# A change to a kernel

A Trainium2 kernel in raw Bass. Each change is traced through the code before it is run; then its result is given, and at the end why.

## The inputs

The reference program's inputs, by name, type and shape:

~~~text
x: float32 [6250, 256]
src: int32 [100000]
dst: int32 [100000]
edge_type_16: int32 [100000]
L0_gnn_relvectors: float32 [16, 256]
L0_gnn_w_ih: float32 [768, 256]
L0_gnn_w_hh: float32 [768, 256]
L0_gnn_b_ih: float32 [768]
L0_gnn_b_hh: float32 [768]
L0_ffn_sW1: float32 [256, 256]
L0_ffn_sb1: float32 [256]
L0_ffn_sW2: float32 [256, 128]
L0_ffn_sb2: float32 [128]
L0_ffn_sW3: float32 [128, 256]
L0_ffn_sb3: float32 [256]
L0_ffn_eW1: float32 [4, 256, 128]
L0_ffn_eb1: float32 [4, 128]
L0_ffn_eW2: float32 [4, 128, 64]
L0_ffn_eb2: float32 [4, 64]
L0_ffn_eW3: float32 [4, 64, 256]
L0_ffn_eb3: float32 [4, 256]
L0_ffn_gW: float32 [256, 4]
L0_ffn_gb: float32 [4]
L1_gnn_W: float32 [256, 256]
L1_gnn_b: float32 [256]
L1_ffn_Wr: float32 [256, 8]
L1_ffn_br: float32 [8]
L1_ffn_ln_g: float32 [8, 256]
L1_ffn_ln_b: float32 [8, 256]
L1_ffn_W1: float32 [8, 256, 1024]
L1_ffn_b1: float32 [8, 1024]
L1_ffn_W2: float32 [8, 1024, 256]
L1_ffn_b2: float32 [8, 256]
~~~

## The kernel

This version passes the check below. Parts that the changes do not touch are left out, as marked.

~~~python
from contextlib import ExitStack
import concourse.bass as bass
from concourse import mybir
F32 = mybir.dt.float32
F16 = mybir.dt.float16
FR = mybir.dt.float32r
I32 = mybir.dt.int32
ALU = mybir.AluOpType
ACT = mybir.ActivationFunctionType
AX = mybir.AxisListType.X
ds = bass.ds
P = 128
N = 6250
D = 256
C = D // P
NE = 100000
RELS = 16
NT = (N + P - 1) // P
NPAD = NT * P
GW = 4
GROUPS = NT // GW
SIZES = [1] + [GW] * (GROUPS - 1) + [GW // 2] * 2
LAST = len(SIZES) - 1
W = GW * P
EP, EJ = 112, 7
CHUNKS = EP * EJ
U = 4
M = 8
MH = 8
LANDED = 4
BLOCKS = CHUNKS // U
PASS = -(-(BLOCKS + M) // M) * M
SPAN = 1024
KCOLS = (1 + PASS) * U
PARTS = 2
ROW = PARTS * D
TYPES = 32
SCALE = 2048.0
BIG = float(1 << 20)
EPS = 1e-5
H = 1024
HC = H // P
E0 = 4
G_HIGH, G_ONE, G_LOW, G_AGAIN, G_ROWS = 0, 4, 5, 9, 14
E1 = 8
TT = 256
SUB = TT // P
CAP = NPAD + TT
ECOLS = CAP // P
LCOLS = E1 * ECOLS + SUB
NROW = D + E1
TILES_MIN = 3
TURN_CREDIT = 3
CREDIT = 1
LOOP = "the loop's bounds and the edge windows keep it inside"
def program(nc, a, out):
    assert NT == GROUPS * GW + 1 and EP * EJ * P >= NE and BLOCKS % LANDED == 0 and BLOCKS % 2 == 0 and M == MH and PASS % M == 0
    def narrow(value, low, high):
        return nc.s_assert_within(value, low, high, skip_runtime_bounds_check_because=LOOP)
    with ExitStack() as ctx:
        def sem(name):
            return ctx.enter_context(nc.semaphore(name))
        def sb(name, shape, dt, where=None):
            return (where or ctx).enter_context(nc.sbuf_tensor(name, shape, dt))
        bank = [ctx.enter_context(nc.psum_tensor(f"bank{i}", [P, 512], F32)) for i in range(8)]
        free_after = nc.dram_tensor("free_after", (NT, PASS), I32).ap()
        table1 = nc.dram_tensor("table1", (NPAD, PARTS * D), F16).ap()
        table2 = nc.dram_tensor("table2", (NPAD, PARTS * D), F16).ap()
        normal = nc.dram_tensor("normal", (NPAD, NROW), F32).ap()
# ... lines 70 to 79 left out
        to_list = sb("to_list", [P, LCOLS], I32)
        from_list = sb("from_list", [P, LCOLS], I32)
        lists = sb("lists", [1, 3 * E1 + 1], I32)
        ts_idx = sb("ts_idx", [P, GW, E1], F32)
        def x_cols(first, count):
            return x_res[:, ds(first * D, count * D)]
# ... lines 86 to 104 left out
        def settled(eng):
            eng.sem_inc(waits_passed, 1)
        def halves(w):
            return [(half, 2 * half, min(2, w - 2 * half)) for half in range((w + 1) // 2)]
        class Chain:
            def __init__(self, eng, name, per):
                self.eng, self.sem, self.per = eng, sem(name), per
            def begin(self, round_):
                base = round_ * self.per
                self.base, self.n = base if isinstance(base, int) else self.eng.snap(base), 0
            def link(self, instruction):
                self.n += 1
                instruction.then_inc(self.sem, 1)
                self.eng.wait_ge(self.sem, self.base + self.n)
            def end(self):
                assert self.n <= self.per, self.n
                if self.n < self.per:
                    self.eng.sem_inc(self.sem, self.per - self.n)
        def size(g):
            return SIZES[g] if isinstance(g, int) else GW
        def first_tile(g):
            return NT - first_window(g) - size(g) if isinstance(g, int) else g * -GW + (NT - 1)
        def slot_of(g, i):
            return size(g) - 1 - i
        def first_window(g):
            return sum(SIZES[:g]) if isinstance(g, int) else g * GW - (GW - 1)
        def ln_stats(dve, chain, var_ready, std_ready, g, w, w0):
            ln_variance(dve, chain, var_ready, w, w0, stats, mean_var)
            ln_rstd_(dve, chain, std_ready, g, w, stdev, rstd)
        def ln_variance(dve, chain, var_ready, w, w0, stats_, mean_var_):
            settled(dve)
            for i in range(w):
                last = nc.vector.bn_stats(stats_[:, i, :], x_cols(w0 + i, 1))
            chain.link(last)
            settled(dve)
            for i in range(w):
                last = nc.vector.bn_aggr(mean_var_[:, i, :], stats_[:, i, :])
            last.then_inc(var_ready, 1)
        def ln_rstd_(dve, chain, std_ready, g, w, stdev_, rstd_):
            dve.wait_ge(std_ready, g + 1)
            chain.link(nc.vector.reciprocal(rstd_[:, 0:w], stdev_[:, 0:w]))
        def ln_apply(w0, w, out_=None, mean_var_=None, rstd_=None):
            out_, mean_var_, rstd_ = out_ or h4, mean_var_ or mean_var, rstd_ or rstd
            for i in range(w):
                last = nc.vector.tensor_scalar(out_[:, i, :], x_cols(w0 + i, 1), mean_var_[:, i, 0:1],
                                               rstd_[:, i:i + 1], ALU.subtract, ALU.mult)
            return last
        def ln_sqrt(act, var_ready, std_ready, g, w, mean_var_=None, stdev_=None, scaled=False):
            mean_var_, stdev_ = mean_var_ or mean_var, stdev_ or stdev
            act.wait_ge(var_ready, g + 1)
            nc.scalar.activation(stdev_[:, 0:w], mean_var_[:, 0:w, 1], ACT.Sqrt, bias=(eps_scaled if scaled else eps)[:, 0:1],
                                 scale=1.0 / SCALE ** 2 if scaled else 1.0).then_inc(std_ready, 1)
# ... lines 157 to 162 left out
        def layer_buffers(n, where):
            return (sb(f"rows{n}", [P, M * U, ROW], F16, where),
                    sb(f"onehot{n}", [P, MH * U, P], F16, where), sb(f"spare{n}", [P, 1], F32, where),
                    sb(f"stats{n}", [P, GW, 6], F32, where), sb(f"mean_var{n}", [P, GW, 2], F32, where),
                    sb(f"stdev{n}", [P, GW], F32, where), sb(f"rstd{n}", [P, GW], F32, where))
# ... lines 168 to 171 left out
        def wt(name, shape):
            weights[name] = sb(name, shape, F32, layer0)
            return weights[name]
        def split_wt(name, shape):
            return tuple(sb(f"{name}_{half}", shape, FR, layer0) for half in ("high", "low"))
# ... lines 177 to 207 left out
        mirror = sb("mirror", [P, EP], F32, setup)
        coli = sb("coli", [64, 4], I32, setup)
        tables = sb("tables", [1, 8, NT], F32, setup)
        seen_i = sb("seen_i", [1, NT], I32, setup)
        on_pass = sb("on_pass", [64, 2, NT], F32, setup)
        hot_words = onehot[:, :, :].rearrange("p s d -> p (s d)").bitcast(F32)
        upto, upto_i, base_i, free_i = (hot_words[:, k * PASS:(k + 1) * PASS] for k in range(4))
        upto_i, base_i, free_i = (v.bitcast(I32) for v in (upto_i, base_i, free_i))
        at_block = hot_words[:, 4 * PASS:6 * PASS].rearrange("p (k d) -> p k d", d=PASS)
        ring_words = rows[:, :, :].rearrange("p s d -> p (s d)").bitcast(F32)
# ... lines 218 to 226 left out
        def table1_groups(eng, stages):
            with eng.Fori(0, GROUPS // 2) as pair:
                both = [stages(pair * 2 + turn_, GW, turns[turn_]) for turn_ in range(2)]
                for steps in zip(*both):
                    for step in steps:
                        step()
            for step in stages(GROUPS, 1, turns[0]):
                step()
        assert GROUPS % 2 == 0
        edges_clear = sem("edges_clear")
# ... lines 237 to 257 left out
        EDGE_LOADS = 9
        with nc.Block() as block:
            @block.sync
            def _(sp):
# ... lines 262 to 279 left out
                def store(g, w, buffers):
                    part_ = buffers[5]
                    sp.wait_ge(s_lo, TURN_CREDIT + 2 * g + (2 if w > 1 else 1))
                    sp.dma_start(table1[ds(g * W, w * P), :].rearrange("(t p) d -> p t d", p=P),
                                 part_[:, 0:w, :]).then_inc(s_out, 16)
                    sp.wait_ge(s_out, 16 * g + 16)
                    sp.sem_inc(s_left, 1)
                table1_groups(sp, lambda g, w, buffers: [lambda: store(g, w, buffers)])
                sp.wait_ge(free_stored, 16)
            @block.gpsimd
# ... lines 290 to 318 left out
            def _(act):
                n = 0
                def load(dst, src):
                    nonlocal n
                    n += 1
                    act.dma_start(dst, src, allow_slow_non_contiguous=True).then_inc(loads_done, 16)
# ... lines 325 to 346 left out
                load(b_l2[:, 1:3], a["L0_ffn_eb2"].rearrange("(q r) k -> (r k) q", r=2))
                for at in (G_HIGH, G_LOW, G_AGAIN):
                    load(b_l3_raw[at:at + E0, :], a["L0_ffn_eb3"])
                for at in (G_ONE, G_AGAIN + E0):
                    load(b_l3_raw[at:at + 1, :], a["L0_ffn_sb3"].rearrange("(j p) -> j p", j=1))
                load(gb[:, :], a["L0_ffn_gb"].rearrange("(j p) -> j p", j=1).to_broadcast([P, E0]))
                load(br[:, :], a["L1_ffn_br"].rearrange("(j p) -> j p", j=1).to_broadcast([P, E1]))
                weights["loads"] = n
                def stages(g, w, buffers):
                    _, mean_var_, stdev_, _, h4_, part_ = buffers
                    def high():
                        for half, lo, k in halves(w):
                            act.wait_ge(s_h, g + 1)
                            act.wait_ge(s_left, g + CREDIT)
                            nc.scalar.activation(part_[:, lo:lo + k, 0:D], h4_[:, lo:lo + k, :],
                                                 ACT.Copy).then_inc(s_hi, 1)
                    return [lambda: ln_sqrt(act, s_var, s_std, g, w, mean_var_, stdev_, True), high]
                act.wait_ge(consts_ready, 4)
                act.sem_inc(s_lo, TURN_CREDIT)
# ... lines 366 to 381 left out
            def _(dve):
# ... lines 383 to 439 left out
                def scan(values, other, op):
                    step = 1
                    while step < NT:
                        nc.vector.tensor_copy(other[:, 0:step], values[:, 0:step])
                        chain.link(nc.vector.tensor_tensor(other[:, step:NT], values[:, step:NT],
                                                           values[:, 0:NT - step], op))
                        values, other, step = other, values, step * 2
                    return values
                nc.vector.tensor_copy(upto[:, :], upto_i[:, :])
# ... lines 449 to 496 left out
                def columns(first):
                    return ident[0:G_ROWS, first:first + E0].unsqueeze(2).to_broadcast([G_ROWS, E0, 64])
# ... lines 499 to 507 left out
                    def variance():
                        variance_chain.begin(g)
                        ln_variance(dve, variance_chain, s_var, w, g * GW, stats_, mean_var_)
                    def normalise():
                        rstd_chain.begin(g)
                        ln_rstd_(dve, rstd_chain, s_std, g, w, stdev_, rstd_)
                        nc.vector.tensor_copy(ln_mean[:, ds(g * GW, w)], mean_var_[:, 0:w, 0])
                        nc.vector.tensor_scalar(ln_rstd[:, ds(g * GW, w)], rstd_[:, 0:w], 1.0 / SCALE, None, ALU.mult)
                        dve.wait_ge(s_hi, TURN_CREDIT + 2 * g - 2)
                        ln_apply(g * GW, w, h4_, mean_var_, rstd_).then_inc(s_h, 1)
                    def first_rest():
                        dve.wait_ge(s_h, g + 1)
                        for half, lo, k in halves(w):
                            dve.wait_ge(s_hi, TURN_CREDIT + 2 * g + half + 1)
                            nc.vector.tensor_tensor(part_[:, lo:lo + k, D:2 * D], h4_[:, lo:lo + k, :],
                                                    part_[:, lo:lo + k, 0:D], ALU.subtract).then_inc(s_lo, 1)
# ... lines 524 to 599 left out
            def __init__(self, name, table, with_types):
                self.table, self.with_types = table, with_types
                self.landed = [sem(f"{name}_rows_landed{m}") for m in range(LANDED)]
                self.rows_ready = sem(name + "_rows_ready")
                self.frees = sem(name + "_frees")
                self.used = sem(name + "_used")
                self.hot = sem(name + "_onehot_ready")
                self.done = sem(name + "_window_done")
                self.evacuated = sem(name + "_window_evacuated")
        def window_first(eng, t):
            return eng.value_load(windows[0:1, ds(t, 1)], min_val=0, max_val=NT * PASS)
        def ring(eng, n, blocks):
            return narrow(eng.snap((n % blocks) * U), 0, (blocks - 1) * U)
        def pool_chunks(pool, q, run):
            count = pool.value_load(passes[0:1, 0:1], min_val=1, max_val=NT)
            with pool.Fori(0, count) as p:
                pool.dma_start(frees[:, :], free_after[ds(p, 1), :]).then_inc(q.frees, 16)
                pool.wait_ge(q.frees, p * 16 + 16)
                settled(pool)
                def ready(i, blocks):
                    pool.wait_ge(q.landed[i % LANDED],
                                 p * (BLOCKS // LANDED * 16 * U) + (i // LANDED + 1) * (16 * U))
                    pool.sem_inc(q.rows_ready, blocks)
                def free(i):
                    pool.wait_ge(q.used, pool.value_load(frees[0:1, i:i + 1], min_val=1, max_val=NT * (PASS + 1) + MH))
                    settled(pool)
                free(0)
                for i in range(BLOCKS):
                    for s in range(U):
# ... lines 629 to 631 left out
                        nc.gpsimd.indirect_dma_start(
                            out=rows[:, k % (M * U), 0:ROW], out_offset=None, in_=q.table,
                            in_offset=bass.IndirectOffsetOnAxis(srcT[:, k:k + 1], axis=0)).then_inc(q.landed[i % LANDED], 16)
                    if i + 1 < BLOCKS:
                        free(i + 1)
                    if i % run == run - 1 or i == BLOCKS - 1:
                        ready(i, 1 if i < BLOCKS - 1 else 1 + PASS - BLOCKS)
        def dve_onehots(dve, q, t, late):
            if late:
                blocks = dve.value_load(windows[0:1, ds(t + NT, 1)], min_val=1, max_val=PASS + 1)
                with dve.If(blocks > MH):
                    dve_onehots_of(dve, q, t, MH, blocks)
            else:
                dve_onehots_of(dve, q, t, 0, dve.value_load(early[0:1, ds(t, 1)], min_val=1, max_val=MH))
        def dve_onehots_of(dve, q, t, j0, j1):
            before = dve.snap(window_first(dve, t) + t)
            first = narrow(dve.value_load(windows[0:1, ds(t + 2 * NT, 1)]), 0, PASS)
            base = tbase[:, ds(t, 1)]
            def block_onehots(j):
# ... lines 651 to 665 left out
        def summed(t):
            return bank[5 + t % 2]
        counted = bank[7]
        def pe_window(pe, q, t, acc):
            first = window_first(pe, t)
            blocks = pe.value_load(windows[0:1, ds(t + NT, 1)], min_val=1, max_val=PASS + 1)
            ring_rows, hots = (ring_[:, :, :].rearrange("p s d -> p (s d)") for ring_ in (rows, onehot))
            nc.tensor.matmul(acc[:, 0:ROW], zlhs, zrhs[:, 0:ROW], start=True, stop=False, skip_group_check=True)
# ... lines 674 to 695 left out
        def pe_windows(pe, q, g, i, banks):
            t = first_window(g) + i
            only = isinstance(g, int) and g == 0
            if q.with_types and t >= 2:
                pe.wait_ge(q.evacuated, t - 1)
            if not q.with_types and not (isinstance(t, int) and t < GW):
                pe.wait_ge(q.evacuated, t + 1 - GW)
            if not q.with_types and only:
                i = GW - 1
            pe_window(pe, q, t, summed(t) if q.with_types else banks[i])
        def router_buffers(name, where, experts):
            f = {k: sb(f"{name}_{k}", [P, GW, experts], F32, where) for k in ("lg", "ex", "p", "c", "eq1", "eq2", "p2")}
            f.update({k: sb(f"{name}_{k}", [P, GW], F32, where) for k in ("m", "m1", "m2", "i", "s", "w1", "w2", "e")})
            return f
        def router_logits(f, chain, logits, bias, w, experts):
            lg = f["lg"][:, 0:w, 0:experts]
            chain.link(nc.vector.tensor_tensor(lg, logits.rearrange("p (t e) -> p t e", e=experts),
                                               bias[:, :].unsqueeze(1).to_broadcast([P, w, experts]), ALU.add))
            chain.link(nc.vector.tensor_reduce(f["m"][:, 0:w], lg, AX, ALU.max))
            m = f["m"][:, 0:w].unsqueeze(2).to_broadcast([P, w, experts])
            return nc.vector.tensor_tensor(lg, lg, m, ALU.subtract)
        def router_choice(f, chain, w, experts):
            def wide(v):
                return v[:, 0:w].unsqueeze(2).to_broadcast([P, w, experts])
# ... lines 720 to 748 left out
        S = {n: sem("d_" + n) for n in names}
# ... lines 750 to 752 left out
        def per_half(w):
            return 1 if w > 2 else 2
        def pe_d0(pe, g, w):
            pe.wait_ge(S["h4_ready"], g + 1)
            for c in range(C):
                for i in range(w):
                    last = nc.tensor.transpose(bank[c][:, i * P:(i + 1) * P], h4_in[:, i, c * P:(c + 1) * P], ident[:, :])
            last.then_inc(S["hT_ps"], 1)
        def pe_d1(pe, g, w):
# ... lines 762 to 781 left out
            def products(acc, o, terms, begin, end, waits=()):
                steps = [(w_half, m_half, k) for w_, m_ in terms
                         for w_half, m_half in ((w_[0], m_[0]), (w_[1], m_[0]), (w_[0], m_[1])) for k in range(C)]
                for at, (w_half, m_half, k) in enumerate(steps):
                    for where, name in waits:
                        if where == at:
                            pe.wait_ge(S[name], g + 1)
                    last = nc.tensor.matmul(acc, w_half[:, k, o:o + P], m_half[:, k, 0:n],
                                            start=begin and at == 0, stop=end and at == len(steps) - 1)
                return last
            hidden, inputs = (whhT, (t_high, t_low)), (wihT, (red_high, red_low))
# ... lines 793 to 811 left out
        def pe_d2(pe, g, w):
            n = w * P
            pe.wait_ge(S["hnew"], 2 * g + 2)
            for i in range(w):
                for c in range(C):
                    o = (i % 2) * D + c * P
                    last = nc.tensor.transpose(bank[3 + i // 2][:, o:o + P], nT[:, c, i * P:(i + 1) * P], ident[:, :])
            last.then_inc(S["back_ps"], 1)
        def turn(g, w, b0, b1, ready, done, pe):
            pe.wait_ge(S[ready], g + 1)
            for c, b in enumerate((b0, b1)):
                for i in range(w):
                    last = nc.tensor.transpose(bank[b][:, i * P:(i + 1) * P], h4[:, i, c * P:(c + 1) * P], ident[:, :])
            last.then_inc(S[done], 1)
# ... lines 826 to 865 left out
            def l3(half_of, j, weight, begin, end):
                for half, lo, k in halves(w):
                    for i in range(lo, lo + k):
                        last = nc.tensor.matmul(bank[3 + half][:, (i - lo) * D:(i - lo + 1) * D],
                                                half_of[:, j, i * P:(i + 1) * P], weight, start=begin and i == lo,
                                                stop=end, skip_group_check=True)
                    if end:
                        last.then_inc(S["l3_ps"], per_half(w))
# ... lines 874 to 891 left out
        def act_d0(act, g, w):
            n = w * P
            act.wait_ge(S["hT_ps"], g + 1)
            for c in range(C):
                last = nc.scalar.activation(t_high[:, c, 0:n], bank[c][:, 0:n], ACT.Copy)
            last.then_inc(S["hT_high"], 1)
# ... lines 898 to 921 left out
        def act_d2(act, g, w):
            ln_sqrt(act, S["x1_var"], S["x1_std"], g, w)
        def act_turned(act, g, w, b0, b1, done_ps, done_sb):
            act.wait_ge(S[done_ps], g + 1)
            for c, b in enumerate((b0, b1)):
                last = nc.scalar.activation(t0[:, c, 0:w * P], bank[b][:, 0:w * P], ACT.Copy)
            last.then_inc(S[done_sb], 1)
# ... lines 929 to 959 left out
        def act_d5(act, g, w):
            act.wait_ge(S["table2_out"], 16 * g + 16)
            act.wait_ge(S["h2_ready"], g + 1)
            for half, lo, k in halves(w):
                nc.scalar.activation(part[:, lo:lo + k, 0:D], h4[:, lo:lo + k, :],
                                     ACT.Copy).then_inc(S["hi_done"], per_half(w))
            act.wait_ge(S["lo_done"], CREDIT + 2 * g + 2)
            act.dma_start(table2[ds(first_tile(g) * P, w * P), :].rearrange("(t p) d -> p t d", p=P),
                          part[:, 0:w, :]).then_inc(S["table2_out"], 16)
        def normalised(dve, g, w):
            dve.wait_ge(S["hT_ps"], g)
            for i in range(w):
                t = first_tile(g) + i
                last = nc.vector.tensor_scalar(h4_in[:, i, :], x_cols(t, 1), ln_mean[:, ds(t, 1)], ln_rstd[:, ds(t, 1)],
                                               ALU.subtract, ALU.mult)
            last.then_inc(S["h4_ready"], 1)
        def dve_low(dve, g, w, low, high, b0, b1, high_name, low_name):
            dve.wait_ge(S[high_name], g + 1)
            for c, b in enumerate((b0, b1)):
                last = nc.vector.tensor_tensor(low[:, c, 0:w * P], bank[b][:, 0:w * P], high[:, c, 0:w * P].bitcast(F32),
                                               ALU.subtract)
            last.then_inc(S[low_name], 1)
# ... lines 982 to 1043 left out
            def a2_rest(j):
                dve.wait_ge(S["l2_act"], 6 * g + 4 + j)
                nc.vector.tensor_tensor(a2_low[:, j, 0:w * P], a2T[:, j, 0:w * P], a2_high[:, j, 0:w * P].bitcast(F32),
                                        ALU.subtract).then_inc(S["gated"], 1)
# ... lines 1048 to 1066 left out
        def dve_d5(dve, chain, g, w):
            for half, lo, k in halves(w):
                dve.wait_ge(S["hi_done"], CREDIT + 2 * g + half + 1)
                nc.vector.tensor_tensor(part[:, lo:lo + k, D:2 * D], h4[:, lo:lo + k, :],
                                        part[:, lo:lo + k, 0:D], ALU.subtract).then_inc(S["lo_done"], per_half(w))
        def act_emptied1(act, g, i):
            if i != 2:
                act_empty(act, g, i)
# ... lines 1075 to 1085 left out
        def evacuate1(dve, g, i):
            if i != 2:
                dve_empty(dve, g, i)
        def dve_empty(dve, g, i):
            t = first_window(g) + i
            dve.wait_ge(q1.done, t + 1)
            dve.wait_ge(S["high_out"], t + 1)
            nc.vector.tensor_tensor(red4[:, slot_of(g, i), :], red4[:, slot_of(g, i), :], summed(t)[:, D:ROW],
                                    ALU.add).then_inc(q1.evacuated, 1)
        def nothing(g, w):
            return None
# ... lines 1097 to 1136 left out
        with nc.Block() as block:
            @block.gpsimd
            def _(pool):
                pool_chunks(pool, q1, 2)
            @block.tensor
            def _(pe):
                pe.sem_inc(q1.used, MH)
                run_graph(lambda g, i: pe_windows(pe, q1, g, i, None),
                          [lambda g, w, f=f: f(pe, g, w) for f in (pe_d1, pe_d2, pe_d3, pe_d4)] + [nothing], pe)
            @block.scalar
            def _(act):
                act.sem_inc(S["hi_done"], CREDIT)
                act.sem_inc(S["lo_done"], CREDIT)
                act.dma_start(spare[:, 0:1], zeros[:, 0:1], allow_slow_non_contiguous=True).then_inc(S["table2_out"], 16)
                run_graph(lambda g, i: act_emptied1(act, g, i),
                          [lambda g, w, f=f: f(act, g, w) for f in (act_d1, act_d2, act_d3, act_d4, act_d5)], act)
                act.wait_ge(S["table2_out"], 16 * (LAST + 2))
            @block.vector
            def _(dve):
                chain = Chain(dve, "layer0_chain", 64)
                for at in (G_ONE, G_AGAIN + E0):
                    nc.vector.memset(gate_rows[:, :, at:at + 1].bitcast(F32), 1.0)
                normalised(dve, 0, 1)
                run_graph(dve_gather(dve, q1, evacuate1),
                          [lambda g, w, f=f: f(dve, chain, g, w) for f in (dve_d1, dve_d2, dve_d3, dve_d4, dve_d5)], dve)
        layer0.close()
        ffn = ctx.enter_context(ExitStack())
        W1 = sb("W1", [P, C, H], F32, ffn)
        W2 = sb("W2", [P, HC, D], F32, ffn)
        W1_high, W1_low = ([sb(f"W1_{n}0", [P, C, H], FR, ffn)] for n in ("high", "low"))
        W2_high, W2_low = ([sb(f"W2_{n}0", [P, HC, D], FR, ffn)] for n in ("high", "low"))
        b2 = [sb(f"b2_{b}", [P, D], F32, ffn) for b in range(2)]
        b1 = [sb(f"b1_{b}", [P, HC], F32, ffn) for b in range(2)]
        lng = [sb(f"lng_{b}", [P, 2 * C], F32, ffn) for b in range(2)]
        names = ("raw_loaded small_loaded first_raw_loaded first_small_loaded high_ready weights_ready xs_loaded xs_turned share_taken rows_known xe_high "
                 "xe_ready g1_ps gelu_done hid_high hid_ready y_ps y_ready y_out expert_done out_begun base_loaded base_summed rows_kept").split()
        X = {n: sem("x_" + n) for n in names}
        SMALL = 4
        def expert_loads(b, e):
            raw = ((W1[:, :, :], a["L1_ffn_W1"][ds(e, 1), :, :].rearrange("a (c p) h -> p (a c) h", p=P)),
                   (W2[:, :, :], a["L1_ffn_W2"][ds(e, 1), :, :].rearrange("a (c p) h -> p (a c) h", p=P)))
            small = ((b1[b][:, :], a["L1_ffn_b1"][ds(e, 1), :].rearrange("a (c p) -> p (a c)", p=P)),
                     (b2[b][:, :], a["L1_ffn_b2"][ds(e, 1), :].to_broadcast([P, D])),
                     (lng[b][:, 0:C], a["L1_ffn_ln_g"][ds(e, 1), :].rearrange("a (c p) -> p (a c)", p=P)),
                     (lng[b][:, C:2 * C], a["L1_ffn_ln_b"][ds(e, 1), :].rearrange("a (c p) -> p (a c)", p=P)))
            assert len(small) == SMALL
            return raw, small
        def first_expert(e):
            return "first_" if isinstance(e, int) and e == 0 else ""
        def load_raw(eng, e):
            for dst, src in expert_loads(0, e)[0]:
                eng.dma_start(dst, src, allow_slow_non_contiguous=True).then_inc(X[first_expert(e) + "raw_loaded"], 16)
        def load_small(eng, b, e):
            for dst, src in expert_loads(b, e)[1]:
                eng.dma_start(dst, src, allow_slow_non_contiguous=True).then_inc(X[first_expert(e) + "small_loaded"], 16)
        def small_loaded(eng, e):
            eng.wait_ge(X["first_small_loaded"], 16 * SMALL)
            if not first_expert(e):
                eng.wait_ge(X["small_loaded"], e * (16 * SMALL))
        def act_split(act, b, e):
            act.wait_ge(X[first_expert(e) + "raw_loaded"], e * 32 if not first_expert(e) else 32)
            nc.scalar.activation(W1_high[b][:, :, :], W1[:, :, :], ACT.Copy).then_inc(X["high_ready"], 1)
            nc.scalar.activation(W2_high[b][:, :, :], W2[:, :, :], ACT.Copy).then_inc(X["high_ready"], 1)
        def dve_split_first(dve, b, e):
            dve.wait_ge(X["high_ready"], e * 2 + 1)
            nc.vector.tensor_tensor(W1_low[b][:, :, :], W1[:, :, :], W1_high[b][:, :, :].bitcast(F32),
                                    ALU.subtract).then_inc(X["weights_ready"], 1)
        def dve_split_second(dve, b, e):
            dve.wait_ge(X["high_ready"], e * 2 + 2)
            nc.vector.tensor_tensor(W2_low[b][:, :, :], W2[:, :, :], W2_high[b][:, :, :].bitcast(F32),
                                    ALU.subtract).then_inc(X["weights_ready"], 1)
# ... lines 1208 to 1220 left out
        pos_f = sb("pos_f", [P, GW, 2], F32, layer1)
        pos = sb("pos", [P, 2 * GW], I32, layer1)
        high = sb("high", [P, 2 * GW], I32, layer1)
        high_f = sb("high_f", [P, 2 * GW], F32, layer1)
        low_f = sb("low_f", [P, 2 * GW], F32, layer1)
# ... lines 1226 to 1234 left out
        R = {n: sem("r_" + n) for n in names}
# ... lines 1236 to 1265 left out
        def pe_e2(pe, g, w):
            flat = chosen[:, 0:w, :].rearrange("p t e -> p (t e)")
            pe.wait_ge(R["chosen_ready"], g + 1)
            nc.tensor.matmul(bank[2][:, W // 4:W // 4 + w * E1], ustrict[:, :], flat, start=True, stop=True)
            nc.tensor.matmul(bank[2][:, W // 2:W // 2 + w * E1], ones[:, :], flat, start=True, stop=True).then_inc(R["rank_ps"], 1)
        def pe_e3(pe, g, w):
            first, last_ = isinstance(g, int) and g == 0, isinstance(g, int) and g == LAST
            for k in range(2 * w):
                pe.wait_ge(R["lists_hot"], first_window(g) * 2 + k + 1)
                nc.tensor.matmul(bank[3][:, 0:LCOLS - SUB], lowhot[:, k, :], highhot[:, k, :],
                                 start=first and k == 0, stop=last_ and k == 2 * w - 1,
                                 skip_group_check=True).then_inc(R["listed"], 1)
        def act_e0(act, g, w):
            act.wait_ge(R["sumsT_ps"], g + 1)
            for c in range(C):
                last = nc.scalar.activation(sumsT[:, c, 0:w * P], bank[c][:, 0:w * P], ACT.Copy)
            last.then_inc(R["sumsT_sb"], 1)
            ln_sqrt(act, R["var"], R["std"], g, w)
        def act_e1(act, g, w):
            n = w * P
            act.wait_ge(R["xnT_ps"], g + 1)
            for c in range(C):
                last = nc.scalar.activation(xnT[:, c, 0:n], bank[c][:, 0:n], ACT.Copy)
            last.then_inc(R["xnT_sb"], 1)
            act.wait_ge(R["lg_ready"], g + 1)
            nc.scalar.activation(f1["ex"][:, 0:w, :], f1["lg"][:, 0:w, :], ACT.Exp).then_inc(R["ex_ready"], 1)
        def act_e3(act, g, w):
            act.wait_ge(R["xn_ready"], g + 1)
            act.wait_ge(R["gates_ready"], g + 1)
            act.dma_start(normal[ds(first_tile(g) * P, w * P), :].rearrange("(t p) d -> p t d", p=P),
                          xn[:, 0:w, :]).then_inc(R["xn_out"], 16)
# ... lines 1297 to 1366 left out
        def evacuate2(dve, g, i):
            t = first_window(g) + i
            acc = BANKS2[i] if not (isinstance(t, int) and t == 0) else BANKS2[GW - 1]
            dve.wait_ge(q2.done, t + 1)
            dve.wait_ge(R["high_out"], t + 1)
            nc.vector.tensor_tensor(sums4[:, slot_of(g, i), :], sums4[:, slot_of(g, i), :], acc[:, D:ROW],
                                    ALU.add).then_inc(q2.evacuated, 1)
        def act_high_out(act, g, i):
            t = first_window(g) + i
            acc = BANKS2[i] if not (isinstance(t, int) and t == 0) else BANKS2[GW - 1]
            act.wait_ge(q2.done, t + 1)
            if not (isinstance(g, int) and g == 0):
                act.wait_ge(R["sumsT_ps"], g)
            nc.scalar.activation(sums4[:, slot_of(g, i), :], acc[:, 0:D], ACT.Copy).then_inc(R["high_out"], 1)
        with nc.Block() as block:
# ... lines 1382 to 1393 left out
            def _(pool):
                nc.gpsimd.iota(from_list[:, :], pattern=[[1, LCOLS]], base=0,
                               channel_multiplier=0).then_inc(R["cols_ready"], 1)
                pool_chunks(pool, q2, 3)
            @block.tensor
            def _(pe):
                pe.sem_inc(q2.used, MH)
                steps = [lambda g, w: pe_e0(pe, g, w), lambda g, w: pe_e1(pe, g, w), lambda g, w: pe_e2(pe, g, w), lambda g, w: pe_e3(pe, g, w), nothing]
                run_graph(lambda g, i: pe_windows(pe, q2, g, i, BANKS2), steps, pe)
            @block.scalar
            def _(act):
                act.dma_start(gcn_b[:, :], a["L1_gnn_b"].rearrange("(j p) -> j p", j=1).to_broadcast([P, D]),
                              allow_slow_non_contiguous=True).then_inc(R["gcn_b_loaded"], 16)
                load_raw(act, 0)
                load_small(act, 0, 0)
                act_split(act, 0, 0)
                run_graph(lambda g, i: act_high_out(act, g, i), [lambda g, w: act_e0(act, g, w), lambda g, w: act_e1(act, g, w),
                                              nothing, lambda g, w: act_e3(act, g, w), nothing], act)
                act.wait_ge(R["xn_out"], 16 * (LAST + 1))
            @block.vector
            def _(dve):
# ... lines 1415 to 1420 left out
                dve.wait_ge(R["cols_ready"], 1)
                nc.vector.tensor_copy(iota_cols[:, :], from_list[:, :])
                start.link(nc.vector.tensor_copy(place_f[:, :], place[:, :]))
                dve.sem_inc(R["cols_ready"], 1)
                chain = Chain(dve, "layer1_chain", 64)
                run_graph(dve_gather(dve, q2, evacuate2),
                          [lambda g, w, f=f: f(dve, chain, g, w) for f in (dve_e1, dve_e2, dve_e3)] + [nothing, nothing], dve)
                rows_i, tiles_i = lists[0:1, 0:E1], lists[0:1, E1:2 * E1]
                start.link(nc.vector.tensor_tensor(rows_i, count[0:1, :], region[0:1, :], ALU.subtract))
                start.link(nc.vector.tensor_scalar(tiles_i, rows_i, float(TT - 1), float(TILES_MIN * TT), ALU.add, ALU.max))
                start.link(nc.vector.tensor_single_scalar(tiles_i, tiles_i, TT.bit_length() - 1, ALU.arith_shift_right))
                start.link(nc.vector.memset(lists[0:1, 2 * E1:2 * E1 + 1], 0))
                for e in range(E1):
                    start.link(nc.vector.tensor_tensor(lists[0:1, 2 * E1 + e + 1:2 * E1 + e + 2],
                                                       lists[0:1, 2 * E1 + e:2 * E1 + e + 1],
                                                       lists[0:1, E1 + e:E1 + e + 1], ALU.add))
                listed = bank[3][:, 0:LCOLS - SUB]
                all_, empty = slice(0, LCOLS - SUB), slice(LCOLS - SUB, LCOLS)
                nc.vector.memset(to_list[:, empty], NPAD)
                nc.vector.memset(from_list[:, empty], 0)
                dve.wait_ge(R["listed"], 2 * NT)
                nc.vector.tensor_scalar(past_end[:, all_], listed, 0.0, float(NPAD), ALU.is_equal, ALU.mult)
                start.link(nc.vector.tensor_scalar(from_list[:, all_], listed, 1.0, 0.0, ALU.subtract, ALU.max))
                nc.vector.tensor_tensor(to_list[:, all_], from_list[:, all_], past_end[:, all_], ALU.add)
        layer1.close()
        for halves_, name, shape in ((W1_high, "W1_high1", [P, C, H]), (W1_low, "W1_low1", [P, C, H]),
                                     (W2_high, "W2_high1", [P, HC, D]), (W2_low, "W2_low1", [P, HC, D])):
            halves_.append(sb(name, shape, FR, ffn))
        xs = sb("xs", [P, SUB, NROW], F32, ffn)
        ys = sb("ys", [P, SUB, D], F32, ffn)
        rows_of, rows_before, to_new, to_old = (sb(name, [P, SUB], I32, ffn) for name in
                                                ("rows_of", "rows_before", "to_new", "to_old"))
        base = sb("base", [P, SUB, D], F32, ffn)
        xe = sb("xe", [P, C, TT], F32, ffn)
        xe_high, xe_low = (sb(f"xe_{n}", [P, C, TT], FR, ffn) for n in ("high", "low"))
        hid = sb("hid", [P, HC, TT], F32, ffn)
        hid_high, hid_low = (sb(f"hid_{n}", [P, HC, TT], FR, ffn) for n in ("high", "low"))
        share, share_of_tile = (sb(name, [P, SUB], F32, ffn) for name in ("share", "share_of_tile"))
        PAIRS = HC // 2
        def expert_tiles(eng, body, before_expert=None, beside=(), after_expert=None):
            with eng.Fori(0, E1 // 2) as pair:
                for b in range(2):
                    e = pair * 2 + b
                    if before_expert:
                        before_expert(b, e, pair)
                    tiles = eng.value_load(lists[0:1, ds(e + E1, 1)], min_val=TILES_MIN, max_val=NPAD // TT + 1)
                    first = eng.value_load(lists[0:1, ds(e + 2 * E1, 1)], min_val=0, max_val=E1 * (NPAD // TT + 1))
                    for j, step in enumerate(beside):
                        body(b, e, j, eng.snap(first + j), lambda: step(b, e, pair))
                    with eng.Fori(len(beside), tiles) as j:
                        body(b, e, j, eng.snap(first + j), lambda: None)
                    if after_expert:
                        after_expert(b, e, pair)
        def all_tiles(eng):
            return eng.value_load(lists[0:1, 3 * E1:3 * E1 + 1], min_val=TILES_MIN * E1, max_val=E1 * (NPAD // TT + 1))
        def weights_ready(eng):
            return lambda b, e, pair: eng.wait_ge(X["weights_ready"], e * 2 + 2)
        def expert_ready(eng):
            def ready(b, e, pair):
                eng.wait_ge(X["weights_ready"], e * 2 + 2)
                eng.wait_ge(X["first_small_loaded"], 16 * SMALL)
                eng.wait_ge(X["small_loaded"], e * (16 * SMALL) + CREDIT)
            return ready
        def unless_last(eng, b, pair, step):
            if b == 0:
                step()
            else:
                with eng.If(pair < E1 // 2 - 1):
                    step()
        with nc.Block() as block:
            @block.sync
# ... lines 1492 to 1498 left out
                        settled(sp)
                        def next_small():
                            sp.wait_ge(X["weights_ready"], e * 2 + 4)
                            settled(sp)
                            load_small(sp, 1 - b, narrow(e + 1, 1, E1 - 1))
                        unless_last(sp, b, pair, next_small)
                        with sp.If(pair < E1 // 2 - 1):
                            load_raw(sp, narrow(e + 2, 2, E1 - 1))
            @block.gpsimd
            def _(pool):
                def load(n, at):
                    pool.wait_ge(X["xs_turned"], n + CREDIT)
                    pool.wait_ge(X["share_taken"], n + CREDIT)
                    settled(pool)
                    nc.gpsimd.tensor_copy(rows_of[:, :], from_list[:, at]).then_inc(X["rows_known"], 1)
                    pool.wait_ge(X["rows_known"], n + 1)
                    settled(pool)
                    for s in range(SUB):
                        nc.gpsimd.indirect_dma_start(
                            out=xs[:, s, :], out_offset=None, in_=normal,
                            in_offset=bass.IndirectOffsetOnAxis(rows_of[:, s:s + 1], axis=0)).then_inc(X["xs_loaded"], 16)
                def store(n):
                    for s in range(SUB):
                        pool.wait_ge(X["y_ready"], n * SUB + s + 1)
                        settled(pool)
                        nc.gpsimd.indirect_dma_start(
                            out=out, out_offset=bass.IndirectOffsetOnAxis(to_old[:, s:s + 1], axis=0),
                            in_=ys[:, s, :], in_offset=None, bounds_check=N - 1, oob_is_err=False).then_inc(X["y_out"], 16)
                def load_base(n):
                    pool.wait_ge(X["rows_kept"], n + 1)
                    pool.wait_ge(X["y_out"], n * (16 * SUB) + 16 * SUB)
                    settled(pool)
                    for s in range(SUB):
                        nc.gpsimd.indirect_dma_start(
                            out=base[:, s, :], out_offset=None, in_=out,
                            in_offset=bass.IndirectOffsetOnAxis(rows_before[:, s:s + 1], axis=0),
                            bounds_check=N - 1, oob_is_err=False).then_inc(X["base_loaded"], 16)
                def tile(b, e, j, n, step):
                    at = ds(narrow(pool.snap(e * ECOLS + j * SUB), 0, LCOLS - SUB), SUB)
                    load(n, at)
                    pool.wait_ge(X["out_begun"], 16 * (LAST + 1))
                    settled(pool)
                    store(n)
                    load_base(n)
                expert_tiles(pool, tile)
                n = all_tiles(pool)
                load(n, slice(LCOLS - SUB, LCOLS))
                store(n)
                load_base(n)
                store(n + 1)
                pool.wait_ge(X["y_out"], n * (16 * SUB) + 2 * 16 * SUB)
                pool.wait_ge(X["xs_loaded"], n * (16 * SUB) + 16 * SUB)
            @block.tensor
            def _(pe):
                def turn_tile(n):
                    pe.wait_ge(X["xs_loaded"], n * (16 * SUB) + 16 * SUB)
                    for c in range(C):
                        for s in range(SUB):
                            o = c * TT + s * P
                            last = nc.tensor.transpose(bank[0][:, o:o + P], xs[:, s, c * P:(c + 1) * P],
                                                       ident[:, :])
                    last.then_inc(X["xs_turned"], 1)
                def halves_product(acc, weights_, moving, start, stop):
                    w_high, w_low = weights_
                    m_high, m_low = moving
                    nc.tensor.matmul(acc, w_high, m_high, start=start, stop=False)
                    nc.tensor.matmul(acc, w_high, m_low, start=False, stop=False)
                    return nc.tensor.matmul(acc, w_low, m_high, start=False, stop=stop)
                def tile(b, e, j, n, step):
                    pe.wait_ge(X["xe_ready"], n + 1)
                    for hc in range(HC):
                        if hc % 2 == 0:
                            pe.wait_ge(X["gelu_done"], n * HC + hc + 2)
                        o = (hc % 2) * TT
                        for c in range(C):
                            block_ = slice(hc * P, (hc + 1) * P)
                            last = halves_product(bank[1 + hc // 2][:, o:o + TT],
                                                  (W1_high[b][:, c, block_], W1_low[b][:, c, block_]),
                                                  (xe_high[:, c, :], xe_low[:, c, :]), c == 0, c == C - 1)
                        if hc % 2 == 1:
                            last.then_inc(X["g1_ps"], 1)
                    turn_tile(n + 1)
                    pe.wait_ge(X["y_ready"], n * SUB + 2 * SUB)
                    for hc in range(HC):
                        if hc % 2 == 0:
                            pe.wait_ge(X["hid_ready"], n * PAIRS + hc // 2 + 1)
                        for s in range(SUB):
                            tokens = slice(s * P, (s + 1) * P)
                            last = halves_product(bank[5 + s][:, 0:D], (hid_high[:, hc, tokens], hid_low[:, hc, tokens]),
                                                  (W2_high[b][:, hc, :], W2_low[b][:, hc, :]), hc == 0, hc == HC - 1)
                    last.then_inc(X["y_ps"], 1)
                def expert_end(b, e, pair):
                    nc.tensor.matmul(bank[7][:, 0:P], zeros[:, 0:P], zeros[:, 0:P], start=True,
                                     stop=True).then_inc(X["expert_done"], 1)
# ... lines 1593 to 1597 left out
                turn_tile(0)
                expert_tiles(pe, tile, weights_ready(pe), (), expert_end)
            @block.scalar
            def _(act):
                act.sem_inc(X["gelu_done"], HC)
                def tile(b, e, j, n, step):
                    for pair in range(PAIRS):
                        act.wait_ge(X["g1_ps"], n * PAIRS + pair + 1)
                        for hc in (2 * pair, 2 * pair + 1):
                            o = (hc % 2) * TT
                            nc.scalar.activation(hid[:, hc, :], bank[1 + pair][:, o:o + TT], ACT.Gelu,
                                                 bias=b1[b][:, hc:hc + 1]).then_inc(X["gelu_done"], 1)
                        act.wait_ge(X["gelu_done"], n * HC + HC + 2 * pair + 2)
                        both = slice(2 * pair, 2 * pair + 2)
                        nc.scalar.activation(hid_high[:, both, :], hid[:, both, :], ACT.Copy).then_inc(X["hid_high"], 1)
                    step()
                expert_tiles(act, tile, expert_ready(act), (lambda b, e, pair: unless_last(
                    act, b, pair, lambda: act_split(act, 1 - b, e + 1)),))
            @block.vector
            def _(dve):
                def results_out(n, b):
                    dve.wait_ge(X["base_loaded"], n * (16 * SUB) + 16 * SUB)
                    dve.wait_ge(X["rows_kept"], n + 1)
                    for s in range(SUB):
                        nc.vector.scalar_tensor_tensor(base[:, s, :], b2[b][:, :], share_of_tile[:, s:s + 1], base[:, s, :],
                                                       ALU.mult, ALU.add).then_inc(X["base_summed"], 1)
                    dve.wait_ge(X["y_out"], n * (16 * SUB) + 16 * SUB)
                    nc.vector.tensor_copy(to_old[:, :], to_new[:, :])
                    dve.wait_ge(X["y_ps"], n + 1)
                    dve.wait_ge(X["base_summed"], n * SUB + SUB)
                    for s in range(SUB):
                        nc.vector.scalar_tensor_tensor(ys[:, s, :], bank[5 + s][:, 0:D], share_of_tile[:, s:s + 1],
                                                       base[:, s, :], ALU.mult, ALU.add).then_inc(X["y_ready"], 1)
                def tile(b, e, j, n, step):
                    at = ds(narrow(dve.snap(e * ECOLS + j * SUB), 0, LCOLS - SUB), SUB)
                    dve.wait_ge(X["xs_turned"], CREDIT + n + 1)
                    dve.wait_ge(X["rows_kept"], n + 1)
                    settled(dve)
                    nc.vector.tensor_copy(share[:, :], xs[:, :, ds(e + D, 1)].rearrange("p s a -> p (s a)")).then_inc(X["share_taken"], 1)
                    for c in range(C):
                        last = nc.vector.tensor_scalar(xe[:, c, :], bank[0][:, c * TT:(c + 1) * TT], lng[b][:, c:c + 1],
                                                       lng[b][:, C + c:C + c + 1], ALU.mult, ALU.add)
                    last.then_inc(X["xe_high"], 1)
                    dve.wait_ge(X["xe_high"], 2 * n + 1)
                    nc.vector.tensor_copy(xe_high[:, :, :], xe[:, :, :]).then_inc(X["xe_high"], 1)
                    dve.wait_ge(X["xe_high"], 2 * n + 2)
                    nc.vector.tensor_tensor(xe_low[:, :, :], xe[:, :, :], xe_high[:, :, :].bitcast(F32),
                                            ALU.subtract).then_inc(X["xe_ready"], 1)
                    step()
                    results_out(n, 1 - b if isinstance(j, int) and j == 0 else b)
                    dve.wait_ge(X["y_ready"], n * SUB + 2 * SUB)
                    dve.wait_ge(X["share_taken"], CREDIT + n + 1)
                    settled(dve)
                    nc.vector.tensor_copy(to_new[:, :], to_list[:, at])
                    nc.vector.tensor_copy(share_of_tile[:, :], share[:, :])
                    nc.vector.tensor_copy(rows_before[:, :], from_list[:, at]).then_inc(X["rows_kept"], 1)
                    for pair in range(PAIRS):
                        dve.wait_ge(X["hid_high"], n * PAIRS + pair + 1)
                        both = slice(2 * pair, 2 * pair + 2)
                        nc.vector.tensor_tensor(hid_low[:, both, :], hid[:, both, :], hid_high[:, both, :].bitcast(F32),
                                                ALU.subtract).then_inc(X["hid_ready"], 1)
                dve.sem_inc(X["share_taken"], CREDIT)
                nc.vector.tensor_copy(to_new[:, :], to_list[:, LCOLS - SUB:LCOLS])
                nc.vector.tensor_copy(to_old[:, :], to_list[:, LCOLS - SUB:LCOLS])
                nc.vector.memset(b2[1][:, :], 0.0)
                nc.vector.memset(ys[:, :, :], 0.0).then_inc(X["y_ready"], SUB)
                nc.vector.memset(rows_before[:, :], 0)
                nc.vector.memset(share_of_tile[:, :], 0.0).then_inc(X["rows_kept"], 1)
                def second_rest(rest):
                    return lambda b, e, pair: unless_last(dve, b, pair, lambda: rest(dve, 1 - b, e + 1))
                expert_tiles(dve, tile, expert_ready(dve),
                             (lambda b, e, pair: None, second_rest(dve_split_first), second_rest(dve_split_second)))
                n = all_tiles(dve)
                results_out(n, 1)
        ffn.close()
_INS = ["x", "src", "dst", "edge_type_16", "L0_gnn_relvectors", "L0_gnn_w_ih", "L0_gnn_w_hh", "L0_gnn_b_ih",
        "L0_gnn_b_hh", "L0_ffn_sW1", "L0_ffn_sb1", "L0_ffn_sW2", "L0_ffn_sb2", "L0_ffn_sW3", "L0_ffn_sb3",
        "L0_ffn_eW1", "L0_ffn_eb1", "L0_ffn_eW2", "L0_ffn_eb2", "L0_ffn_eW3", "L0_ffn_eb3", "L0_ffn_gW",
        "L0_ffn_gb", "L1_gnn_W", "L1_gnn_b", "L1_ffn_Wr", "L1_ffn_br", "L1_ffn_ln_g", "L1_ffn_ln_b",
        "L1_ffn_W1", "L1_ffn_b1", "L1_ffn_W2", "L1_ffn_b2"]
def kernel(**inputs):
    import numpy as _np
    import concourse.bacc as _bacc
    from concourse import mybir as _mybir
    from concourse.bass_utils import run_bass_kernel_spmd as _run
    nc = _bacc.Bacc("TRN2", target_bir_lowering=False, num_devices=1)
    arrays, args = {}, {}
    for name in _INS:
        v = _np.ascontiguousarray(inputs[name])
        arrays[f"in_{name}_dram"] = v
        args[name] = nc.dram_tensor(f"in_{name}_dram", v.shape, _mybir.dt.from_np(v.dtype), kind="ExternalInput").ap()
    out = nc.dram_tensor("out_0_dram", (N, D), _mybir.dt.float32, kind="ExternalOutput").ap()
    program(nc, args, out)
    r = _run(nc, [arrays], core_ids=[0])
    return r.results[0]["out_0_dram"]
~~~

## The check

Each version is built for the chip and then run in the instruction-level simulator with its race detector on. The run must end, and the outputs must be finite and agree with the reference within bounds. A version can fail by a data race, a semaphore race, a deadlock, NaN or inf, wrong values, a read of memory that it has not written, or a refusal by the build. The simulator fills memory that was never written with NaN and refuses most reads of bytes that still belong to an earlier tile.

## Change 1, to the kernel above

~~~diff
--- before.py
+++ after.py
@@ -1448,8 +1448,8 @@
             halves_.append(sb(name, shape, FR, ffn))
         xs = sb("xs", [P, SUB, NROW], F32, ffn)
         ys = sb("ys", [P, SUB, D], F32, ffn)
-        rows_of, rows_before, to_new, to_old = (sb(name, [P, SUB], I32, ffn) for name in
-                                                ("rows_of", "rows_before", "to_new", "to_old"))
+        rows_of, to_new, to_old = (sb(name, [P, SUB], I32, ffn) for name in
+                                                ("rows_of", "to_new", "to_old"))
         base = sb("base", [P, SUB, D], F32, ffn)
         xe = sb("xe", [P, C, TT], F32, ffn)
         xe_high, xe_low = (sb(f"xe_{n}", [P, C, TT], FR, ffn) for n in ("high", "low"))
@@ -1526,12 +1526,11 @@
                             in_=ys[:, s, :], in_offset=None, bounds_check=N - 1, oob_is_err=False).then_inc(X["y_out"], 16)
                 def load_base(n):
                     pool.wait_ge(X["rows_kept"], n + 1)
-                    pool.wait_ge(X["y_out"], n * (16 * SUB) + 16 * SUB)
                     settled(pool)
                     for s in range(SUB):
                         nc.gpsimd.indirect_dma_start(
                             out=base[:, s, :], out_offset=None, in_=out,
-                            in_offset=bass.IndirectOffsetOnAxis(rows_before[:, s:s + 1], axis=0),
+                            in_offset=bass.IndirectOffsetOnAxis(to_new[:, s:s + 1], axis=0),
                             bounds_check=N - 1, oob_is_err=False).then_inc(X["base_loaded"], 16)
                 def tile(b, e, j, n, step):
                     at = ds(narrow(pool.snap(e * ECOLS + j * SUB), 0, LCOLS - SUB), SUB)
@@ -1539,8 +1538,13 @@
                     pool.wait_ge(X["out_begun"], 16 * (LAST + 1))
                     settled(pool)
                     store(n)
+                    step()
                     load_base(n)
-                expert_tiles(pool, tile)
+                nothing_yet = (lambda b, e, pair: None)
+                def expert_before_is_out(b, e, pair):
+                    n = pool.value_load(lists[0:1, ds(e + 2 * E1, 1)], min_val=0, max_val=E1 * (NPAD // TT + 1))
+                    pool.wait_ge(X["y_out"], n * (16 * SUB) + 2 * 16 * SUB)
+                expert_tiles(pool, tile, None, (nothing_yet, expert_before_is_out))
                 n = all_tiles(pool)
                 load(n, slice(LCOLS - SUB, LCOLS))
                 store(n)
@@ -1648,9 +1652,8 @@
                     dve.wait_ge(X["y_ready"], n * SUB + 2 * SUB)
                     dve.wait_ge(X["share_taken"], CREDIT + n + 1)
                     settled(dve)
-                    nc.vector.tensor_copy(to_new[:, :], to_list[:, at])
                     nc.vector.tensor_copy(share_of_tile[:, :], share[:, :])
-                    nc.vector.tensor_copy(rows_before[:, :], from_list[:, at]).then_inc(X["rows_kept"], 1)
+                    nc.vector.tensor_copy(to_new[:, :], to_list[:, at]).then_inc(X["rows_kept"], 1)
                     for pair in range(PAIRS):
                         dve.wait_ge(X["hid_high"], n * PAIRS + pair + 1)
                         both = slice(2 * pair, 2 * pair + 2)
@@ -1661,7 +1664,6 @@
                 nc.vector.tensor_copy(to_old[:, :], to_list[:, LCOLS - SUB:LCOLS])
                 nc.vector.memset(b2[1][:, :], 0.0)
                 nc.vector.memset(ys[:, :, :], 0.0).then_inc(X["y_ready"], SUB)
-                nc.vector.memset(rows_before[:, :], 0)
                 nc.vector.memset(share_of_tile[:, :], 0.0).then_inc(X["rows_kept"], 1)
                 def second_rest(rest):
                     return lambda b, e, pair: unless_last(dve, b, pair, lambda: rest(dve, 1 - b, e + 1))
~~~

### Trace

1. The diff, hunk by hunk.
- Hunk 1 drops the SBUF tensor `rows_before`.
- Hunk 2, in `load_base`, removes the wait on `y_out`; the gather from `out` into `base` takes its offsets from `to_new` instead of `rows_before`.
- Hunk 3 adds `step()` between `store(n)` and `load_base(n)` on GpSimd. `beside` gets two steps: nothing for j=0, and for j=1 a wait `y_out >= first*32 + 64`.
- Hunk 4 moves the VectorE write of `to_new` to the place of the `rows_before` write and gives it the `rows_kept` increment.
- Hunk 5 drops the memset of `rows_before`.

2. The numbering. SUB = 2, so one `store` or `load_base` adds 32. VectorE's `results_out(n)` runs in tile n before `to_new` is overwritten. It copies `to_old <- to_new`, which holds the rows of tile n-1. `y_ready` starts at 2 from the memset, and `results_out(n)` raises it to 2n+4. `store(n)` waits for `y_ready >= 2n+s+1`, so it stores what `results_out(n-1)` wrote, the rows of tile n-2. `load_base(n)` waits for `rows_kept >= n+1`, reached at the end of VectorE tile n-1, and gathers the rows of tile n-1. `store(0)` and `store(1)` use the empty columns, value NPAD = 6272 > N-1 = 6249, with `oob_is_err=False`.

3. Is `to_new` written before the first gather reads it? The prologue writes `to_new` from `to_list[:, LCOLS - SUB:LCOLS]`, and the later memset of `share_of_tile` carries `rows_kept` = 1. `load_base(0)` waits for that value. In the loop the increment is on the `to_new` copy itself. The tensor is I32 in SBUF like `rows_before`, so the operand is legal.

4. Is `to_new` overwritten while the gather still reads it? VectorE tile n writes `to_new` after `results_out(n)`, which begins with `dve.wait_ge(X["base_loaded"], n * (16 * SUB) + 16 * SUB)`, so `load_base(n)` has completed. Its read for `to_old` is followed by the `ys` writes and `dve.wait_ge(X["y_ready"], n * SUB + 2 * SUB)`. Those two waits cover both readers.

5. Is `base` written before its first read? In the old code `rows_before` was 0 for `load_base(0)`, so both gathers fetched row 0 of `out` into all 128 partitions. Now `load_base(0)` has offsets from `nc.vector.memset(to_list[:, empty], NPAD)`: all 256 are 6272, beyond `bounds_check=N - 1`. The store relies on such offsets being dropped, and the gather has the same two arguments, so no row of `out` is fetched. `base` is allocated after `layer1.close()`, and the printed prologue clears `b2[1]`, `ys` and `share_of_tile` but not `base`. `results_out(0, 1)` then executes `scalar_tensor_tensor(base[:, s, :], b2[b][:, :], share_of_tile[:, s:s + 1], base[:, s, :], ALU.mult, ALU.add)`, which reads `base`. If the skipped rows stay untouched, this reads bytes never written under that name, either left by layer 1 or filled with NaN. The Trainium skill does not say whether a skipped gather row is left alone or filled. Lines 1492 to 1498 and 1593 to 1597 are left out and belong to the SP and TensorE programs.

6. How far would such a value travel? `ys = bank*0 + base` would carry it, and `store(1)` has `to_old` = 6272 everywhere, so it does not reach `out`. The fault lies in the read in `results_out(0)`, not in the output. The same holds later for padding slots, where `to_list` is NPAD: stale `base` rows are summed and then dropped.

7. Is the write of `base` ordered after its last reader? `load_base(n)` overwrites `base`, which `results_out(n-1)` read. `store(n)` precedes it on GpSimd and waits for `y_ready >= 2n+2`, the last increment of `results_out(n-1)`. That order survives the removed wait.

8. Do the removed waits leave reads of `out` unordered? With F the first tile of expert e, `load_base(F+1)` gathers the rows of tile F. Expert e-1's last tile F-1 is written by `store(F+1)`, complete at `y_out` = 32(F+2) = 32F+64, which is the new wait at j=1. For F=0 it waits for 64; for F=3, 160. Both stores were issued before the wait, so it can be met. `load_base(F)` gathers tile F-1 while `store(F)` writes tile F-2, the same expert because TILES_MIN = 3. A token appears once in an expert's list and padding is now skipped, so the rows are disjoint. The Trainium skill, "DMA: Bandwidth & Descriptors", states that the same queue does not order a read after an earlier DMA's write; here no row is shared. Whether the detector judges an indirect DMA by rows or by the whole of `out` is not stated.

9. Does `y_out` still have one meaning for each wait? The old `load_base(n)` waited for 32n+32 before anything further was issued. VectorE still waits for `y_out >= 32n+32` in `results_out(n)`. `store(n+1)` needs `y_ready >= 2n+3`, which is raised only after that wait. So no increment of `store(n+1)` can fill the count. The GpSimd wait for 32F+64 comes before `store(F+2)` is issued. In the tail, `store(n + 1)` also depends on `results_out(n)`. Every wait is for a full count.

10. Does `base_loaded` stay unambiguous? `load_base(n+1)` waits for `rows_kept >= n+2`, which VectorE raises after its wait for 32n+32. In the tail there is no further load. No overlap arises.

11. Deadlock and loop shape. `beside` peels j=0 and j=1, then `Fori(2, tiles)` runs with tiles >= 3, at least one trip. The offset `e * ECOLS + j * SUB` works for integer j. The added `value_load` copies a line of `expert_tiles` with the same bounds. `load_base(0)` needs only `rows_kept` = 1, and with all offsets skipped it must still add 32, as `store(0)` does in the same condition. No cycle appears.

12. Weighing. The semaphores on `y_out`, `base_loaded` and `rows_kept` close in steps 7 to 10, and the row-level order on `out` holds. The race report of step 8 is only possible and depends on how finely `out` is tracked; `store(0)` and `load_base(0)` touch no row of it. The read of step 5 happens on every schedule, in VectorE's first tile, before any real store. It depends on skipped rows not counting as written. The forecast is a refused read of `base` in `results_out(0)`, with NaN on the way second, and a pass if the skipped rows are treated as written.

Verdict before the run: it reads memory that it has not written, or goes out of bounds (chance of passing: 30 in 100).

### Result

The version passed the check. It also gave the right result on a Trainium2 chip.

## Why change 1 passed

A near version failed with a data race:

~~~text
RaceCondition: Single-core race (core 0)
READ(out_0_dram) without proper synchronization with prior op WRITE(out_0_dram) that updates x_y_out to 704, but this READ only waited on x_y_out >= 672. Both are SDMA packets (numbered per (queue, engine) ring, over the whole run, in the order their producers registered them): prior is packet #1699 on SWDGE queue 0 (qPoolDynamic) engine 12; current is packet #1700 on SWDGE queue 0 (qPoolDynamic) engine 8: different SDMA engines of one queue, and nothing but a waited semaphore orders packets across engines. Remedy: wait the earlier DMA's semaphore before issuing the later one, or keep every pa [cut]
[cut]
~~~

From that version to this one:

~~~diff
--- before.py
+++ after.py
@@ -1449,6 +1449,6 @@
         xs = sb("xs", [P, SUB, NROW], F32, ffn)
         ys = sb("ys", [P, SUB, D], F32, ffn)
-        rows_of, rows_before, to_new, to_old = (sb(name, [P, SUB], I32, ffn) for name in
-                                                ("rows_of", "rows_before", "to_new", "to_old"))
+        rows_of, to_new, to_old = (sb(name, [P, SUB], I32, ffn) for name in
+                                                ("rows_of", "to_new", "to_old"))
         base = sb("base", [P, SUB, D], F32, ffn)
         xe = sb("xe", [P, C, TT], F32, ffn)
@@ -1531,5 +1531,5 @@
                         nc.gpsimd.indirect_dma_start(
                             out=base[:, s, :], out_offset=None, in_=out,
-                            in_offset=bass.IndirectOffsetOnAxis(rows_before[:, s:s + 1], axis=0),
+                            in_offset=bass.IndirectOffsetOnAxis(to_new[:, s:s + 1], axis=0),
                             bounds_check=N - 1, oob_is_err=False).then_inc(X["base_loaded"], 16)
                 def tile(b, e, j, n, step):
@@ -1653,7 +1653,6 @@
                     dve.wait_ge(X["share_taken"], CREDIT + n + 1)
                     settled(dve)
-                    nc.vector.tensor_copy(to_new[:, :], to_list[:, at])
                     nc.vector.tensor_copy(share_of_tile[:, :], share[:, :])
-                    nc.vector.tensor_copy(rows_before[:, :], from_list[:, at]).then_inc(X["rows_kept"], 1)
+                    nc.vector.tensor_copy(to_new[:, :], to_list[:, at]).then_inc(X["rows_kept"], 1)
                     for pair in range(PAIRS):
                         dve.wait_ge(X["hid_high"], n * PAIRS + pair + 1)
@@ -1666,5 +1665,4 @@
                 nc.vector.memset(b2[1][:, :], 0.0)
                 nc.vector.memset(ys[:, :, :], 0.0).then_inc(X["y_ready"], SUB)
-                nc.vector.memset(rows_before[:, :], 0)
                 nc.vector.memset(share_of_tile[:, :], 0.0).then_inc(X["rows_kept"], 1)
                 def second_rest(rest):
~~~

The exposed place is `load_base(n)`, which now runs while `store(n)` is in flight on `out`. The Trainium skill, "DMA: Bandwidth & Descriptors", states that only a waited completion semaphore orders a read after an earlier DMA's write, and the message agrees. Safety therefore rests on disjoint rows.

At an expert boundary the wait `n * (16 * SUB) + 2 * 16 * SUB` covers the earlier expert's last store. Inside an expert, `IndirectOffsetOnAxis(to_new[:, s:s + 1], axis=0)` keeps the rows apart. A padding slot holds 0 in `from_list` (`ALU.subtract, ALU.max`) but NPAD in `to_list`, beyond `bounds_check=N - 1`.

The near version gathered through `rows_before`, copied from `from_list[:, at]`, so padding read row 0. `store(21)` completes at 704, and the read knew only 672, the end of `store(20)`. The pair is likely `store(21)` writing row 0 and a padding slot of `load_base(21)`; the message names no row. The original kernel used `rows_before` too, protected by the `y_out` wait in `load_base`.

No printed line shows what a skipped row leaves in `base`. Their sums go to `ys` slots whose `to_old` is NPAD, which the store drops. The simulator raised no refusal, and the chip run gave the right result.

The trace in hindsight. Step 12 went wrong: "It depends on skipped rows not counting as written" was an untested assumption, yet it was ranked first because the read happens "on every schedule". Only the read was certain. Step 5 had left open how a skipped gather row is treated.

The printed code showed two gathers naming `out=base[:, s, :]`, waited through `base_loaded` before the sums in `results_out(0)`. Step 6 had already shown that the values never reach `out`. No printed line proved a refusal, and the check refused nothing. Why it accepted the read is not shown; likely the gather counts as the write of its whole destination (not run separately).

Step 8 held the real risk and closed it with "padding is now skipped", without noting that `from_list` padding would have read row 0. The two runs suggest that the detector follows the rows touched. The counts in steps 2, 8 and 9 recount correctly.

To carry over. When a wait between an indirect store and an indirect gather of one DRAM tensor is removed, list the rows that both can touch in flight, including the index that padding slots carry. A fault that rests on how skipped out-of-bounds rows are treated counts as possible only, when that treatment is not shown.
